# Renamed PSUM slot views, an inlined load counter, and reworked waits at the start of each channel block's aggregation in the criss-cross attention and whitening kernel

A Trainium2 kernel in raw Bass, reviewed for correctness before it was run.

## The reference

~~~python
import numpy as np
import jax
import jax.numpy as jnp
def _softmax(x, axis=-1):
    return jax.nn.softmax(x, axis=axis)
def _gelu(x):
    return jax.nn.gelu(x, approximate=True)
def _silu(x):
    return jax.nn.silu(x)
def _sigmoid(x):
    return jax.nn.sigmoid(x)
def _layernorm(x, axis=-1, eps=1e-5):
    m = jnp.mean(x, axis=axis, keepdims=True)
    v = jnp.var(x, axis=axis, keepdims=True)
    return (x - m) / jnp.sqrt(v + eps)
def _scatter_add(tgt, idx, src, axis=0):
    return tgt.at[idx].add(src)
def _segment_sum(src, seg, n):
    return jax.ops.segment_sum(src, seg, n)
kernel_name = 'mk_conv_seq_d2_conv_nchw512_d00502'
def setup_inputs(seed: int = 0):
    np.random.seed(seed)
    _w = jnp.asarray
    def _rec_inputs():
        import jax
        import jax.numpy as jnp
        _gk = jax.random.key(seed)
        x = -9.26e-05 + 0.9999 * jax.random.normal(jax.random.fold_in(_gk, 1), (8, 512, 96, 96), jnp.float32)
        return x
    x = _rec_inputs()
    def _L0_conv_setup():
        import jax, jax.numpy as jnp
        import numpy as np
        N, C, H, W = (8, 512, 96, 96)
        CQK = C // 8
        NEG = -1e+30
        key = jax.random.key(seed)
        ks = jax.random.split(key, 8)
        s = 0.02
        return {'x': jax.random.normal(ks[0], (N, C, H, W), dtype=jnp.float32), 'wq': jax.random.normal(ks[1], (CQK, C), dtype=jnp.float32) * s, 'bq': jax.random.normal(ks[2], (CQK,), dtype=jnp.float32) * s, 'wk': jax.random.normal(ks[3], (CQK, C), dtype=jnp.float32) * s, 'bk': jax.random.normal(ks[4], (CQK,), dtype=jnp.float32) * s, 'wv': jax.random.normal(ks[5], (C, C), dtype=jnp.float32) * s, 'bv': jax.random.normal(ks[6], (C,), dtype=jnp.float32) * s, 'gamma': jnp.float32(0.5)}
    _L0_conv_all = _L0_conv_setup()
    _L0_conv_in = {k: v for k, v in _L0_conv_all.items() if k in ('wq', 'bq', 'wk', 'bk', 'wv', 'bv', 'gamma', )}
    del _L0_conv_all
    def _L1_conv_setup():
        import jax, jax.numpy as jnp
        import numpy as np
        import jax.scipy.linalg as jsl
        EPS = 0.001
        GROUP_SIZE = 16
        key = jax.random.key(seed)
        x = jax.random.normal(key, (32, 512, 56, 56), dtype=jnp.float32)
        return {'x': x}
    _L1_conv_all = _L1_conv_setup()
    _L1_conv_in = {k: v for k, v in _L1_conv_all.items() if k in ()}
    del _L1_conv_all
    return {
        "x": x,
        "L0_conv_wq": _L0_conv_in["wq"],
        "L0_conv_bq": _L0_conv_in["bq"],
        "L0_conv_wk": _L0_conv_in["wk"],
        "L0_conv_bk": _L0_conv_in["bk"],
        "L0_conv_wv": _L0_conv_in["wv"],
        "L0_conv_bv": _L0_conv_in["bv"],
        "L0_conv_gamma": _L0_conv_in["gamma"],
    }
def reference(x, L0_conv_wq, L0_conv_bq, L0_conv_wk, L0_conv_bk, L0_conv_wv, L0_conv_bv, L0_conv_gamma):
    import jax
    import jax.numpy as jnp
    def _L0_conv_ref(x, wq, bq, wk, bk, wv, bv, gamma):
        import jax, jax.numpy as jnp
        import numpy as np
        N, C, H, W = (8, 512, 96, 96)
        CQK = C // 8
        NEG = -1e+30
        q = jnp.einsum('nchw,oc->nohw', x, wq) + bq[None, :, None, None]
        k = jnp.einsum('nchw,oc->nohw', x, wk) + bk[None, :, None, None]
        v = jnp.einsum('nchw,oc->nohw', x, wv) + bv[None, :, None, None]
        h, w = (q.shape[2], q.shape[3])
        e_row = jnp.einsum('ncyx,ncyi->niyx', q, k)
        e_col = jnp.einsum('ncyx,ncix->niyx', q, k)
        diag = jnp.eye(h, dtype=bool)[None, :, :, None]
        e_col = jnp.where(diag, NEG, e_col)
        energy = jnp.concatenate([e_row, e_col], axis=1)
        attn = jax.nn.softmax(energy, axis=1)
        a_row, a_col = (attn[:, :w], attn[:, w:])
        out = jnp.einsum('niyx,ncyi->ncyx', a_row, v) + jnp.einsum('niyx,ncix->ncyx', a_col, v)
        return gamma * out + x
    def _L1_conv_ref(x):
        import jax, jax.numpy as jnp
        import numpy as np
        import jax.scipy.linalg as jsl
        EPS = 0.001
        GROUP_SIZE = 16
        B, C, H, W = x.shape
        gs = GROUP_SIZE
        G = C // gs
        m = jnp.mean(x, axis=(0, 2, 3), keepdims=True)
        xn = x - m
        T = jnp.transpose(xn, (1, 0, 2, 3)).reshape(G, gs, -1)
        N = T.shape[-1]
        f_cov = jnp.einsum('gin,gjn->gij', T, T) / N
        eye = jnp.eye(gs, dtype=x.dtype)
        f_cov_shrinked = (1.0 - EPS) * f_cov + EPS * eye
        L = jnp.linalg.cholesky(f_cov_shrinked)
        Linv = jsl.solve_triangular(L, jnp.broadcast_to(eye, (G, gs, gs)), lower=True)
        dec = jnp.einsum('gij,gjn->gin', Linv, T)
        out = jnp.transpose(dec.reshape(C, B, H, W), (1, 0, 2, 3))
        return out
    def _gn(v, G=32, eps=1e-5):
        B_, C_, H_, W_ = v.shape
        g = v.reshape(B_, G, C_ // G, H_, W_)
        m = jnp.mean(g, axis=(2, 3, 4), keepdims=True)
        s = jnp.var(g, axis=(2, 3, 4), keepdims=True)
        return ((g - m) / jnp.sqrt(s + eps)).reshape(v.shape)
    def _ln_c(v, eps=1e-6):
        m = jnp.mean(v, axis=1, keepdims=True)
        s = jnp.var(v, axis=1, keepdims=True)
        return (v - m) / jnp.sqrt(s + eps)
    def _ln_t(v, eps=1e-5):
        m = jnp.mean(v, axis=-1, keepdims=True)
        s = jnp.var(v, axis=-1, keepdims=True)
        return (v - m) / jnp.sqrt(s + eps)
    def _to_tokens(v):
        B_, C_, H_, W_ = v.shape
        return v.reshape(B_, C_, H_ * W_).transpose(0, 2, 1)
    def _from_tokens(t, like):
        B_, C_, H_, W_ = like.shape
        return t.transpose(0, 2, 1).reshape(B_, C_, H_, W_)
    x = _L0_conv_ref(x, L0_conv_wq, L0_conv_bq, L0_conv_wk, L0_conv_bk, L0_conv_wv, L0_conv_bv, L0_conv_gamma)
    x = _L1_conv_ref(x)
    return x
_drawn_inputs = setup_inputs
def setup_inputs(seed=0):
    import zlib
    import numpy as np
    out = dict(_drawn_inputs(seed))
    spreads = {}
    factors = {'L0_conv_bq': 8.0, 'L0_conv_bk': 8.0, 'L0_conv_bv': 8.0}
    for name, (base, spread) in spreads.items():
        noise = np.random.default_rng([zlib.crc32(name.encode()), seed]).standard_normal(out[name].shape)
        drawn = base * np.exp(spread * noise) if base else spread * noise
        out[name] = jnp.asarray(drawn.astype(out[name].dtype))
    for name, factor in factors.items():
        out[name] = (out[name] * factor).astype(out[name].dtype)
    return out
~~~

## The kernel before

This version passed the check below.

Parts that the change does not touch are left out, as marked.

~~~python
from contextlib import ExitStack
import numpy as np
import concourse.bass as bass
from concourse import mybir
def criss_cross_whitening_kernel(nc, x, wq_t, bq, wk_t, bk, wv_t, bv, gamma, out):
    F32 = mybir.dt.float32
    F16 = mybir.dt.float16
    F32R = mybir.dt.float32r
    ALU = mybir.AluOpType
    ACT = mybir.ActivationFunctionType
    AX = mybir.AxisListType
    ds = bass.ds
    N, C, H, W = x.shape
    P = 128
    HW = H * W
    D = wq_t.shape[1]
    KC = C // P
    TP = 256
    NT = HW // TP
    SUB = TP // P
    TQ = 384
    NQ = HW // TQ
    QS = 6
    R = 8
    NG = H // R
    LS = 128
    RT = 4
    NTR = 2 * H // RT
    TB = 512
    NB = HW // TB
    SB = TB // P
    GS, EPS = 16, 0.001
    GROUPS = C // GS
    BPC = P // GS
    GC = 2 * P + 2
    HALF_TOP = 2.0 ** 15
    ATT_UP = 2.0 ** 14
    QP = 6
    PX = HW // QP
    assert NG % QP == 0 and NG // 4 == 3 and NG % 6 == 0 and NQ % QS == 0 and NB % 3 == 0 and NG % 3 == 0
    assert H == W and NT % 6 == 0 and NB % 2 == 0 and NG % 4 == 0 and H % R == 0 and KC % 2 == 0
    PAIR_V = 2 * NG
    PAIR_A = PAIR_V + NT
    PAIR_USES = PAIR_A + KC * 2 * NG
    READY_A = 2 * NG
    PAIR_READY = READY_A + KC * 2 * NG
    BANK_G = NTR
    BANK_USES = BANK_G + KC * NB
    UNITS = SUB * NT
    D_STAT = 8
    D_FAC = 10
    D_TURN = 12
    TPT = NTR // (NT - D_TURN)
    GE = 6
    V_FIRST = 2
    SUMS = 2 * NG // (D_STAT - V_FIRST)
    Y_PIECE = 3 * TB
    YP = HW // Y_PIECE
    RES = [range(0, YP - 2), range(YP - 2, YP - 1), range(YP - 1, YP)]
    BIASED = NT - V_FIRST + KC - 2
    SMALL = 6
    CHAIN0 = 5
    BOUNDS = 14
# ... lines 64 to 66 left out
    v_dram = nc.dram_tensor("v_dram", [N, KC, HW, 2, P], F16)
    y_dram = nc.dram_tensor("y_dram", [N, KC, P, HW], F32)
# ... lines 69 to 71 left out
    gram_dram = nc.dram_tensor("gram_dram", [C, GC], F32)
    wmat_dram = nc.dram_tensor("wmat_dram", [GROUPS, GS, GS], F32)
    wbias_dram = nc.dram_tensor("wbias_dram", [GROUPS, GS], F32)
    ctx = ExitStack()
    with ctx:
        def sb(name, shape):
            return ctx.enter_context(nc.sbuf_tensor(name, shape, F32))
        def sem(name):
            return ctx.enter_context(nc.semaphore(name))
# ... lines 81 to 83 left out
        wv_hi = ctx.enter_context(nc.sbuf_tensor("wv_hi", [P, KC, C], F32R))
        wv_lo = ctx.enter_context(nc.sbuf_tensor("wv_lo", [P, KC, C], F32R))
        xt = sb("xt", [P, 2, KC, TP])
        xs = ctx.enter_context(nc.sbuf_tensor("xs", [P, 2, 2, KC, P], F32R))
        vbuf = ctx.enter_context(nc.sbuf_tensor("vbuf", [P, 2 * R * 2 * P], F16))
        ytr = ctx.enter_context(nc.sbuf_tensor("ytr", [P, 2, SB, GC], F16))
# ... lines 90 to 113 left out
        bqk_abs = qk[:, 1, KC * C + P + C + KC * 2 * D:KC * C + P + C + KC * 2 * D + 1]
        def qk_line(part, o, l):
            grid = part[0:D, :].rearrange("p (y x) -> p y x", x=W)
            return grid[:, l, :] if o == 0 else grid[:, :, l]
        att_lines = att[0:H, :, :].rearrange("p o (l i) -> p (o l) i", i=H)
        att_parts = att[0:H, :, :].bitcast(F16).rearrange("p o (l h i) -> p (o l) h i", h=2, i=H)
        att4 = att[0:H, :, :].rearrange("p o (l i) -> p o l i", i=H)
        acc4 = qk[:, :, :].rearrange("p u (y x) -> p u y x", x=W)
        max_r, sum_r, max_c, sum_c, joint, fac_ct, fac_r, fac_c = (stat[0:H, i, :] for i in range(8))
        factor = stat[0:H, 6:8, :].rearrange("p o l -> p (o l)")
        shifted = stat[0:H, 8:10, :]
        bias_qk, gam = cst[:, 0:1], cst[:, 1:2]
        w_norm, bv_top = cst[:, 2:3], cst[:, 3:4]
        out_bias = cst[:, 8:12]
        v_up, v_down, y_up, y_down, y_down2, x_top, v_top, y_top, x_col = (cst[:, i:i + 1] for i in range(12, 21))
        qk_up, e_down, qk_top = (cst[:, i:i + 1] for i in range(21, 24))
        wqk_norm, bqk_sum = cst[:, 24:25], cst[:, 25:26]
        pair = ctx.enter_context(nc.psum_tensor("pair", [P, 2, 2, 512], F32))
        bank = ctx.enter_context(nc.psum_tensor("bank", [P, 2, 512], F32))
        gram_ps = ctx.enter_context(nc.psum_tensor("gram_ps", [P, 512], F32))
        stat_ps = ctx.enter_context(nc.psum_tensor("stat_ps", [P, 512], F32))
        agg_ps = [pair[:, 0, :, :], pair[:, 1, :, :], bank[:, :, :]]
        turn_ps = [bank[:, 0, :], bank[:, 1, :], stat_ps[:, :]]
        def agg_lines(v):
            return agg_ps[v].rearrange("p b (r i) -> p (b r) i", i=LS)[:, :, 0:H]
        consts_loaded = sem("consts_loaded")
        consts_made = sem("consts_made")
        weights_scaled = sem("weights_scaled")
        weights_hi = sem("weights_hi")
        weights_lo = sem("weights_lo")
        x_loaded = [sem(f"x_loaded{u}") for u in range(2)]
        xq_loaded = [sem(f"xq_loaded{u}") for u in range(QS)]
        xs_hi = sem("xs_hi")
        xs_lo = sem("xs_lo")
        unit_read = sem("unit_read")
        pair_ready = sem("pair_ready")
        pair_free = sem("pair_free")
        qk_ready = sem("qk_ready")
        qk_free = sem("qk_free")
        qk_high = sem("qk_high")
# ... lines 154 to 157 left out
        bank_high = sem("bank_high")
        bank_free = sem("bank_free")
        v_high = sem("v_high")
        x_seen = sem("x_seen")
# ... lines 162 to 195 left out
        FT = 2304
        FN = HW // FT
        FB = 384
        HFB = FT // FB // 2
# ... lines 200 to 218 left out
        def _(sp):
# ... lines 220 to 227 left out
            with sp.Fori(0, N) as n:
                def load_x(t, u):
                    sp.dma_start(xt[:, u, :, :], x_px[n, :, :, ds(t * TP, TP)]).then_inc(x_loaded[u], 16)
                for u in range(QS):
                    sp.wait_ge(pair_free, n * PAIR_USES + 2)
                    sp.dma_start(xq[:, u, :, :], x_px[n, :, :, u * TQ:(u + 1) * TQ]).then_inc(xq_loaded[u], 16)
                for a, b in ((1, 2), (2, NQ // QS)):
                    with sp.Fori(a, b) as j:
                        for u in range(QS):
                            sp.wait_ge(x_seen, n * NQ + j * QS + (u + 1 - QS))
                            sp.wait_ge(qk_ready, n * NQ + j * QS + (u + 1 - QS))
                            sp.dma_start(xq[:, u, :, :], x_px[n, :, :, ds((j * QS + u) * TQ, TQ)]).then_inc(xq_loaded[u], 16)
                    if a == 1:
                        for u in range(V_FIRST):
# ... lines 242 to 254 left out
                def fetch_v(cc, o, g, v):
                    sp.dma_start(vin[v][0:H, :, :], (v_rows, v_cols)[o][n, cc, :, ds((g * 4 + v) * R, R), :]).then_inc(v_loaded[v], 16)
                def load_residual(cc, p):
                    sp.wait_ge(bank_ready, n * BANK_USES + (BANK_G + (cc - 2) * NB + p * 3 + 5))
                    sp.wait_ge(y_stored[cc % 2][p], n * (KC // 2 * 16) + 32)
                    sp.dma_start(qk[:, cc % 2, p * Y_PIECE:(p + 1) * Y_PIECE],
# ... lines 261 to 313 left out
        def _(pool):
# ... lines 315 to 325 left out
            with pool.Fori(0, N) as n:
# ... lines 327 to 330 left out
                def stage(i, v):
                    pool.wait_ge(factors, n * 2 + 2)
                    pool.wait_ge(bank_ready, n * BANK_USES + i * TPT + (v + 1))
                    l = i * (TPT * RT) + v * RT
                    pool.tensor_tensor(pstage[:, v, :, :], att_lines[:, ds(l, RT), :],
# ... lines 336 to 340 left out
                with pool.Fori(0, NG) as g:
                    pool.wait_ge(exp_done, n * 2 * NG + g + (NG + 1))
                    cols = att4[:, 1, ds(g * R, R), :]
                    pool.tensor_tensor(cols, cols, off_diag[:, :].unsqueeze(1).broadcast_to([H, R, H]), ALU.mult).then_inc(masked, 1)
                with pool.Fori(V_FIRST // 2, D_TURN // 2) as j:
# ... lines 346 to 361 left out
        def _(act):
# ... lines 363 to 367 left out
                    act.sem_inc(y_stored[u][p], 16)
                act.sem_inc(out_stored[u], 16)
            act.sem_inc(fin_free[0], 2)
            act.wait_ge(weights_scaled, 1)
            nc.scalar.copy(wv_hi[:, :, :], wv_gam).then_inc(weights_hi, 1)
            nc.scalar.activation(wqk_abs, wqk[:, :, :], ACT.Abs)
            nc.scalar.activation(bqk_abs, bias_qk, ACT.Abs)
            nc.scalar.activation(wv_abs, wv_gam, ACT.Abs).then_inc(weights_abs, 1)
            with act.Fori(0, N) as n:
                def high_part(t, u, q, load):
                    act.wait_ge(x_loaded[u], n * (NT * 8) + load * 16)
                    act.wait_ge(unit_read, n * UNITS + t * SUB + (q + 3))
                    nc.scalar.copy(xs[:, q, 0, :, :], xt[:, u, :, q::SUB]).then_inc(xs_hi, 1)
                def split_next(t, u):
                    for q in range(SUB):
                        high_part(t + 1, 1 - u, q, load_of(t + 1, 1 - u))
                def load_of(t, u):
                    return t // 2 + 1
                def values_high(t, u, store):
                    act.wait_ge(unit_read, n * UNITS + t * SUB + (SUB + 4))
                    act.wait_ge(v_stored[u], n * (8 * NT) + store * 16 + 16)
                    nc.scalar.activation(vout[:, u, :, :, 0, :].rearrange("p k s c -> p s k c"),
                                         pair[:, u, :, :].rearrange("p s (k c) -> p s k c", c=P),
                                         ACT.Identity, scale=v_up).then_inc(v_high, 1)
                def store_v(t, u, place=PAIR_V):
                    act.wait_ge(pair_free, n * PAIR_USES + t + (place + 3))
                    act.dma_start(v_tile[n, ds(t * P, P), :, :],
                                  vout[:, u, :, :, :, :].rearrange("p k s h c -> p k (s h c)")).then_inc(v_stored[u], 16)
                def turned_high(i, v):
                    act.wait_ge(bank_ready, n * BANK_USES + i * TPT + (v + 3))
                    nc.scalar.activation(att_parts[:, ds(i * (TPT * RT) + v * RT, RT), 0, :],
                                         bank[0:H, v, 0:RT * H].rearrange("p (r i) -> p r i", i=H),
                                         ACT.Copy, scale=ATT_UP).then_inc(bank_high, 1)
                def residual(t, u):
                    for cc in range(2):
                        last = nc.scalar.activation(qk[:, cc, ds(t * TP, TP)], xt[:, u, cc, :], ACT.Identity,
                                                    bias=out_bias[:, cc:cc + 1])
                    last.then_inc(biased, 1)
                for a, b in ((0, NQ // 2 - 3), (NQ // 2 - 3, NQ // 2)):
                    with act.Fori(a, b) as j:
                        for u in range(2):
                            t = j * 2 + u
                            act.wait_ge(qk_ready, n * NQ + t + 1)
                            nc.scalar.activation(qk_raw[:, ds(t * TQ, TQ)], bank[:, u, 0:TQ], ACT.Identity,
                                                 bias=bias_qk).then_inc(qk_free, 1)
                    if a == 0:
                        for q in range(SUB):
                            high_part(0, 0, q, 1)
                def qk_parts(i):
                    nc.scalar.activation(qk_hi[:, i * PX:(i + 1) * PX], qk_raw[:, i * PX:(i + 1) * PX],
# ... lines 418 to 445 left out
                with act.Fori(0, 2 * NG) as g:
                    act.wait_ge(pair_free, n * PAIR_USES + g + (V_FIRST + 3))
                    flat = att[0:H, :, :].rearrange("p o i -> p (o i)")[:, ds(g * R * H, R * H)]
                    nc.scalar.activation(flat, flat, ACT.Exp, scale=e_down[0:H, :]).then_inc(exp_done, 1)
# ... lines 450 to 493 left out
                for cc in range(KC):
                    cu = cc % 2
                    if 0 < cc < KC - 1:
                        act.wait_ge(acc_loaded[1 - cu], n * (YP * 16) + YP * 16)
                        nc.scalar.activation(qk[:, 1 - cu, :], qk[:, 1 - cu, :], ACT.Identity,
                                             bias=out_bias[:, cc + 1:cc + 2]).then_inc(biased, 1)
                    for p in range(YP):
                        if p == 0:
                            act.wait_ge(pair_free, n * PAIR_USES + (PAIR_A + 2 + (cc + 1) * 2 * NG))
                        act.dma_start(y_dram[n, cc, :, p * Y_PIECE:(p + 1) * Y_PIECE],
                                      qk[:, cu, p * Y_PIECE:(p + 1) * Y_PIECE]).then_inc(y_stored[cu][p], 16)
                        for u in range(3):
                            act.wait_ge(bank_ready, n * BANK_USES + (BANK_G + cc * NB + p * 3 + u + 3))
                            act.wait_ge(ytr_free, n * (KC * NB) + (cc * NB + p * 3 + u + 1))
                            nc.scalar.activation(ytr_slots[u][:, :, 0:P], turn_ps[u].rearrange("p (s c) -> p s c", c=P),
                                                 ACT.Copy, scale=y_up).then_inc(bank_high, 1)
# ... lines 510 to 534 left out
        def _(dve):
# ... lines 536 to 557 left out
            with dve.Fori(0, N) as n:
                def values_low(t, u):
                    dve.wait_ge(v_high, n * NT + t + 1)
                    for q in range(SUB):
                        last = nc.vector.scalar_tensor_tensor(
                            vout[:, u, :, q, 1, :], pair[:, u, q, :].rearrange("p (k c) -> p k c", c=P), v_up,
                            vout[:, u, :, q, 0, :], ALU.mult, ALU.subtract)
                    last.then_inc(pair_free, 1)
                def turned_low(i, v):
                    dve.wait_ge(bank_high, n * BANK_USES + i * TPT + (v + 1))
                    l = i * (TPT * RT) + v * RT
                    nc.vector.scalar_tensor_tensor(
                        att_parts[:, ds(l, RT), 1, :], bank[0:H, v, 0:RT * H].rearrange("p (r i) -> p r i", i=H), ATT_UP,
                        att_parts[:, ds(l, RT), 0, :], ALU.mult, ALU.subtract).then_inc(bank_free, 1)
                def small(k, ins, base):
                    ins.then_inc(chain, 1)
                    dve.wait_ge(chain, n * (SMALL + BOUNDS) + (CHAIN0 + base + k))
                with dve.Fori(0, NQ // QS) as j:
                    for u in range(QS):
                        dve.wait_ge(xq_loaded[u], n * (NQ // QS * 16) + j * 16 + 16)
                        nc.vector.tensor_reduce(xmax[:, ds(j * QS + u, 1)], xq[:, u, :, :], AX.XY, ALU.max,
                                                apply_absolute_value=True).then_inc(x_seen, 1)
                dve.wait_ge(x_seen, n * NQ + NQ)
                nc.vector.tensor_reduce(x_col, xmax[:, :], AX.X, ALU.max).then_inc(bound_m, 1)
                dve.wait_ge(bound_t, n * 2 + 1)
                nc.vector.tensor_reduce(x_top[0:1, :], stat_ps[0:1, 0:P], AX.X, ALU.max).then_inc(bound_m, 1)
                dve.wait_ge(bound_t, n * 2 + 2)
                small(1, nc.vector.tensor_copy(x_top, stat_ps[:, P:P + 1]), 0)
                small(2, nc.vector.tensor_scalar(v_top, x_top, w_norm, 1e-20, ALU.mult, ALU.max), 0)
                small(3, nc.vector.tensor_scalar(qk_top, x_top, wqk_norm, bqk_sum, ALU.mult, ALU.add), 0)
                small(4, nc.vector.reciprocal(qk_up, qk_top), 0)
                small(5, nc.vector.tensor_scalar(qk_up, qk_up, HALF_TOP, None, ALU.mult), 0)
                small(6, nc.vector.tensor_scalar(e_down, qk_top, 1.0 / HALF_TOP, None, ALU.mult), 0)
                small(7, nc.vector.tensor_tensor(e_down, e_down, e_down, ALU.mult), 0)
                small(8, nc.vector.tensor_scalar(y_top, x_top, v_top, bv_top, ALU.add, ALU.add), 0)
                small(9, nc.vector.reciprocal(v_up, v_top), 0)
                small(10, nc.vector.reciprocal(y_up, y_top), 0)
                small(11, nc.vector.tensor_scalar(v_up, v_up, HALF_TOP, None, ALU.mult), 0)
                small(12, nc.vector.tensor_scalar(y_up, y_up, HALF_TOP, None, ALU.mult), 0)
                small(13, nc.vector.tensor_scalar(y_down, y_top, 1.0 / HALF_TOP, None, ALU.mult), 0)
                small(14, nc.vector.tensor_scalar(v_down, v_top, 1.0 / (HALF_TOP * ATT_UP), None, ALU.mult), 0)
                nc.vector.tensor_tensor(y_down2, y_down, y_down, ALU.mult).then_inc(bounds_done, 1)
                dve.wait_ge(qk_free, n * NQ + (NQ + 2))
                for t in range(V_FIRST):
                    for i in range(t * QP // V_FIRST, (t + 1) * QP // V_FIRST):
                        dve.wait_ge(qk_high, n * QP + (i + 1))
                        nc.vector.scalar_tensor_tensor(qk_lo[:, i * PX:(i + 1) * PX], qk_raw[:, i * PX:(i + 1) * PX], qk_up,
                                                       qk_hi[:, i * PX:(i + 1) * PX], ALU.mult, ALU.subtract).then_inc(qk_low, 1)
                    values_low(t, t % 2)
                for o in range(2):
                    mx = max_r if o == 0 else max_c
                    with dve.Fori(0, NG // GE) as g:
                        for u in range(GE + 1):
                            if u < GE:
                                dve.wait_ge(pair_ready, n * PAIR_READY + g * GE + (o * NG + u + 1))
                                nc.vector.tensor_reduce(mx[:, ds((g * GE + u) * R, R)], agg_lines((u + 2) % 3)[0:H], AX.X,
                                                        ALU.max).then_inc(group_max, 1)
                            if u > 0:
                                l = (g * GE + (u - 1)) * R
                                dve.wait_ge(group_max, n * 2 * NG + g * GE + (o * NG + u))
                                nc.vector.tensor_tensor(att4[:, o, ds(l, R), :], agg_lines((u + 1) % 3)[0:H],
                                                        mx[:, ds(l, R)].unsqueeze(2).broadcast_to([H, R, H]),
                                                        ALU.subtract).then_inc(pair_free, 1)
                for t in range(V_FIRST, D_STAT):
                    for e in range(SUMS):
                        o, g = divmod((t - V_FIRST) * SUMS + e, NG)
                        if o == 0:
                            dve.wait_ge(exp_done, n * 2 * NG + (g + 1))
                        else:
                            dve.wait_ge(masked, n * NG + (g + 1))
                        nc.vector.tensor_reduce((sum_r, sum_c)[o][:, g * R:(g + 1) * R], att4[:, o, g * R:(g + 1) * R, :],
                                                AX.X, ALU.add).then_inc(sums_done, 1)
                    values_low(t, t % 2)
                dve.wait_ge(stat_t, n * 2 + 1)
                max_ct, sum_ct, fac_ps = (stat_ps[0:H, i * H:(i + 1) * H] for i in range(3))
                small(1, nc.vector.tensor_tensor(joint, max_r, max_ct, ALU.max), BOUNDS)
# ... lines 634 to 637 left out
                small(3, nc.vector.tensor_tensor(fac_ct, sum_ct, shifted[:, 1, :], ALU.mult), BOUNDS)
                small(4, nc.vector.tensor_tensor(joint, fac_r, fac_ct, ALU.add), BOUNDS)
                small(5, nc.vector.reciprocal(joint, joint), BOUNDS)
                nc.vector.tensor_tensor(fac_ct, shifted[:, 1, :], joint, ALU.mult).then_inc(chain, 1)
# ... lines 642 to 652 left out
                            turned_low(j * 2 + u, v)
                nc.vector.memset(ytr_slots[2][:, :, 2 * P:GC], 1.0)
                for cc in range(KC):
                    cu = cc % 2
                    ready = 4 + NT - V_FIRST + max(cc - 1, 0)
                    for o in range(2):
                        with dve.Fori(0, NG // 3) as g:
                            if o == 0:
                                dve.wait_ge(biased, n * BIASED + ready)
                            else:
                                dve.wait_ge(pair_free, n * PAIR_USES + (PAIR_A + 2 + (2 * cc + 1) * NG))
                            for u in range(3):
                                dve.wait_ge(pair_ready, n * PAIR_READY + g * 3 + (READY_A + (2 * cc + o) * NG + u + 1))
                                l = (g * 3 + u) * R
                                dst = acc4[:, cu, ds(l, R), :] if o == 0 else acc4[:, cu, :, ds(l, R)].rearrange("p y r -> p r y")
                                nc.vector.scalar_tensor_tensor(dst, agg_lines(u), v_down, dst, ALU.mult, ALU.add).then_inc(pair_free, 1)
                    with dve.Fori(0, NB // 3) as j:
                        for u in range(3):
                            dve.wait_ge(bank_high, n * BANK_USES + j * 3 + (BANK_G + cc * NB + u + 1))
                            nc.vector.scalar_tensor_tensor(ytr_slots[u][:, :, P:2 * P], turn_ps[u].rearrange("p (s c) -> p s c", c=P),
                                                           y_up, ytr_slots[u][:, :, 0:P], ALU.mult, ALU.subtract).then_inc(bank_free, 1)
                    dve.wait_ge(ytr_free, n * (KC * NB) + ((cc + 1) * NB + 3))
                    nc.vector.scalar_tensor_tensor(gram_sb[:, cc, 2 * P:GC], gram_ps[:, 2 * P:GC], y_down,
                                                   gram_sb[:, cc, 2 * P:GC], ALU.mult, ALU.add)
                    nc.vector.scalar_tensor_tensor(gram_sb[:, cc, 0:2 * P], gram_ps[:, 0:2 * P], y_down2,
                                                   gram_sb[:, cc, 0:2 * P], ALU.mult, ALU.add).then_inc(gram_added, 1)
            steps[0] = CHAIN0 + N * (SMALL + BOUNDS)
            INV = 1.0 / (N * HW)
            dve.wait_ge(gram_in, 48 * BPC)
            link(nc.vector.tensor_tensor(g_cov, g_cov, g_low, ALU.add))
            link(nc.vector.tensor_tensor(g_cov, g_cov, g_low.rearrange("p i j -> p j i"), ALU.add))
            link(nc.vector.tensor_scalar(g_mean, g_sum, INV, None, ALU.mult))
            link(nc.vector.tensor_tensor(g_tmp, g_mean.unsqueeze(2).broadcast_to([GROUPS, GS, GS]),
# ... lines 686 to 691 left out
            link(nc.vector.tensor_scalar(g_tmp, g_eye, EPS, None, ALU.mult))
            link(nc.vector.tensor_tensor(g_aug[:, :, 0:GS], g_aug[:, :, 0:GS], g_tmp, ALU.add))
            link(nc.vector.tensor_copy(g_aug[:, :, GS:2 * GS], g_eye))
            for k in range(GS - 1):
# ... lines 696 to 707 left out
            link(nc.vector.tensor_tensor(g_tmp, g_wt.rearrange("p j i -> p i j"),
                                         g_mean.unsqueeze(1).broadcast_to([GROUPS, GS, GS]), ALU.mult))
            nc.vector.tensor_reduce(g_bias, g_tmp, AX.X, ALU.add, negate=True).then_inc(fact_made, 1)
            nc.vector.memset(wmat, 0.0).then_inc(wmat_zero, 1)
            dve.wait_ge(fact_in, 16 * (BPC + 1))
            with dve.Fori(0, N) as n:
                for cc in range(KC):
                    for f in range(FN):
                        u = f % 2
                        dve.wait_ge(out_stored[u], (n * (KC * FN // 2) + (cc * FN // 2 + f // 2 + 1)) * 16)
                        for b in range(HFB):
                            dve.wait_ge(fin_ready[1], n * (KC * FN * HFB) + ((cc * FN + f + 2) * HFB + b + 1))
                            nc.vector.tensor_scalar(fo[:, u, (2 * b + 1) * FB:(2 * b + 2) * FB],
                                                    pair[:, (f * HFB + b) % 2, 0, 0:FB],
                                                    wbias[:, cc:cc + 1], None, ALU.add).then_inc(fin_free[1], 1)
        @block.tensor
        def _(pe):
# ... lines 725 to 731 left out
            for k in range(KC):
                last = nc.tensor.matmul(stat_ps[:, 0:C], ones_sq, wv_abs[:, k, :], start=k == 0, stop=k == KC - 1)
            for k in range(KC):
                nc.tensor.matmul(gram_ps[:, 0:2 * D], ones_sq, wqk_abs[:, k, :], start=k == 0, stop=k == KC - 1)
            last = nc.tensor.matmul(gram_ps[:, 2 * D:2 * D + 1], ones_sq, bqk_abs, start=True, stop=True)
            last.then_inc(norm_ready, 1)
            with pe.Fori(0, N) as n:
                def project_v(t, u, place=PAIR_V):
                    pe.wait_ge(pair_free, n * PAIR_USES + t + (place + 1))
                    for q in range(SUB):
                        pe.wait_ge(xs_lo, n * UNITS + t * SUB + (q + 1))
                        terms = [(xs[:, q, a, k, :], w[:, k, :]) for k in range(KC)
                                 for a, w in ((1, wv_hi), (0, wv_lo), (0, wv_hi))]
                        for i, (lhs, rhs) in enumerate(terms):
                            last = nc.tensor.matmul(pair[:, u, q, :], lhs, rhs, start=i == 0, stop=i == len(terms) - 1)
                        last.then_inc(unit_read, 1)
                def project_qk(t, u, load):
                    pe.wait_ge(xq_loaded[u], n * (NQ // QS * 16) + load * 16)
                    pe.wait_ge(bank_free, n * BANK_USES + 2)
                    pe.wait_ge(qk_free, n * NQ + t + 1)
                    for k in range(KC):
                        last = nc.tensor.matmul(bank[:, u % 2, 0:TQ], wqk[:, k, :], xq[:, u, k, :], start=k == 0, stop=k == KC - 1)
                    last.then_inc(qk_ready, 1)
                with pe.Fori(0, NQ // QS - 1) as j:
                    for u in range(QS):
                        project_qk(j * QS + u, u, j + 1)
                for t in range(NQ - QS, NQ):
                    if t == NQ - 2:
                        pe.wait_ge(bound_m, n * 2 + 1)
                        nc.tensor.transpose(stat_ps[0:1, 0:P], x_col, ident[:, :]).then_inc(bound_t, 1)
                    if t == NQ - 1:
                        pe.wait_ge(bound_m, n * 2 + 2)
                        nc.tensor.matmul(stat_ps[:, P:P + 1], ones_row[:, :], x_top[0:1, :], start=True, stop=True).then_inc(bound_t, 1)
                    project_qk(t, t % QS, NQ // QS)
                pe.wait_ge(qk_free, n * NQ + (NQ + 2))
                for t in range(V_FIRST):
                    project_v(t, t % 2, 0)
                for e in range(2 * NG):
                    o, g = divmod(e, NG)
                    if e < NG and e % (NG // QP) == 0:
                        pe.wait_ge(qk_low, n * QP + (e // (NG // QP) + 1))
                        pe.wait_ge(keys_moved[e // (NG // QP)], n * 32 + 32)
                    pe.wait_ge(pair_free, n * PAIR_USES + (V_FIRST + e))
                    for r in range(R):
                        l = g * R + r
                        parts = ((qk_lo, k_hi), (qk_hi, k_lo), (qk_hi, k_hi))
                        for i, (q, k) in enumerate(parts):
                            last = nc.tensor.matmul(agg_lines((e + 2) % 3)[0:H, r, :], qk_line(q, o, l), qk_line(k, o, l), start=i == 0, stop=i == 2)
                    last.then_inc(pair_ready, 1)
                with pe.Fori(V_FIRST // 2, D_STAT // 2) as j:
                    for u in range(2):
                        project_v(j * 2 + u, u)
                pe.wait_ge(sums_done, n * 2 * NG + 2 * NG)
                nc.tensor.transpose(stat_ps[0:H, 0:H], max_c, ident[0:H, 0:H])
                nc.tensor.transpose(stat_ps[0:H, H:2 * H], sum_c, ident[0:H, 0:H]).then_inc(stat_t, 1)
                for t in range(D_STAT, D_FAC):
                    project_v(t, t % 2)
                pe.wait_ge(chain, n * (SMALL + BOUNDS) + (CHAIN0 + BOUNDS + 6))
                nc.tensor.transpose(stat_ps[0:H, 2 * H:3 * H], fac_ct, ident[0:H, 0:H]).then_inc(stat_t, 1)
                for t in range(D_FAC, D_TURN):
                    project_v(t, t % 2)
                with pe.Fori(0, (NT - D_TURN) // 2) as j:
                    for u in range(2):
                        project_v(j * 2 + (D_TURN + u), u)
                        for v in range(TPT):
                            pe.wait_ge(staged, n * NTR + j * (2 * TPT) + (u * TPT + v + 1))
                            pe.wait_ge(bank_free, n * BANK_USES + j * (2 * TPT) + (u * TPT + v + 1))
                            for r in range(RT):
                                last = nc.tensor.transpose(bank[0:H, v, r * H:(r + 1) * H], pstage[:, v, r, :], ident[0:H, 0:H])
                            last.then_inc(bank_ready, 1)
                with pe.Fori(0, KC // 2) as cp:
                    for cu in range(2):
                        for a in range(2 * NG):
                            o, g = divmod(a, NG)
                            v = g % 4
                            if a == 0:
                                pe.wait_ge(bank_free, n * BANK_USES + (NTR // 2 + 2))
                            pe.wait_ge(v_loaded[v], n * (KC * NG // 2 * 16) + cp * (NG * 16) + (cu * (NG // 2) + a // 4 + 1) * 16)
                            if a < 3:
                                pe.wait_ge(pair_free, n * PAIR_USES + cp * (4 * NG) + (PAIR_A + cu * 2 * NG + min(a + 1, 2)))
                                if a == 2:
                                    pe.wait_ge(bank_free, n * BANK_USES + cp * (2 * NB) + (BANK_G + cu * NB + 2))
                            else:
                                pe.wait_ge(pair_free, n * PAIR_USES + cp * (4 * NG) + (PAIR_A + cu * 2 * NG + a))
                            for r in range(R):
                                for i, (vh, ah) in enumerate(((1, 0), (0, 1), (0, 0))):
                                    last = nc.tensor.matmul(agg_lines(a % 3)[:, r, :],
                                                            vin[v][0:H, r, vh * P:(vh + 1) * P],
                                                            att_parts[:, a * R + r, ah, :], start=i == 0, stop=i == 2)
                            last.then_inc(pair_ready, 1)
                        def turn(b):
                            if b == 0:
                                pe.wait_ge(pair_free, n * PAIR_USES + cp * (4 * NG) + (PAIR_A + 2 + (cu + 1) * 2 * NG))
                            pe.wait_ge(bank_free, n * BANK_USES + cp * (2 * NB) + (BANK_G + cu * NB + max(b, 2)))
                            for s in range(SB):
                                last = nc.tensor.transpose(turn_ps[b % 3][:, s * P:(s + 1) * P],
                                                           qk[:, cu, (b * SB + s) * P:(b * SB + s + 1) * P], ident[:, :])
                            last.then_inc(bank_ready, 1)
                        def products(b):
                            if b == 0:
                                pe.wait_ge(gram_added, n * KC + cp * 2 + (cu + 1))
                            pe.wait_ge(bank_free, n * BANK_USES + cp * (2 * NB) + (BANK_G + cu * NB + b + 3))
                            for s in range(SB):
                                nc.tensor.matmul(gram_ps[:, 0:GC], ytr_slots[b % 3][:, s, 0:P], ytr_slots[b % 3][:, s, :],
                                                 start=b == 0 and s == 0, stop=False, skip_group_check=True)
                                last = nc.tensor.matmul(gram_ps[:, 2 * P:GC], ytr_slots[b % 3][:, s, P:2 * P], ytr_slots[b % 3][:, s, 2 * P:GC],
                                                        start=False, stop=b == NB - 1 and s == SB - 1, skip_group_check=True)
                            last.then_inc(ytr_free, 1)
                        turn(0)
                        turn(1)
                        for b in range(NB):
                            if b + 2 < NB:
                                turn(b + 2)
                            products(b)
            pe.sem_inc(fin_ready[1], 2 * HFB)
            pe.wait_ge(fact_in, 16 * (BPC + 1))
            with pe.Fori(0, N) as n:
                for cc in range(KC):
                    for f in range(FN):
                        u = f % 2
                        pe.wait_ge(fy_loaded[u], (n * (KC * FN // 2) + (cc * FN // 2 + f // 2 + 1)) * 16)
                        for b in range(HFB):
                            for e, dst in enumerate((bank[:, (f * HFB + b) % 2, 0:FB], pair[:, (f * HFB + b) % 2, 0, 0:FB])):
                                pe.wait_ge(fin_free[e], n * (KC * FN * HFB) + ((cc * FN + f) * HFB + b + 1))
                                nc.tensor.matmul(dst, wmat[:, cc, :], fy[:, u, (2 * b + e) * FB:(2 * b + e + 1) * FB],
                                                 start=True, stop=True).then_inc(fin_ready[e], 1)
def kernel(**inputs):
# ... lines 859 to 871 left out
    args = [nc.dram_tensor(name, a.shape, mybir.dt.from_np(a.dtype), kind="ExternalInput").ap()
            for name, a in arrays.items()]
    out = nc.dram_tensor("out", arrays["x"].shape, mybir.dt.float32, kind="ExternalOutput")
# ... lines 875 to 878 left out
~~~

## The change

The change tidies the kernel and simplifies how the tensor engine enters the aggregation of attention and values. The three-slot PSUM view is renamed `pair_ps` / `pair_lines`, and the small helper `load_of` is folded into its caller. The first three groups of each channel block now share one rule: both `pair` slots and the `bank` slot must be drained, and all attention lines must be turned, before the first product is issued.

~~~diff
--- before.py
+++ after.py
@@ -131,12 +131,12 @@
         pair = ctx.enter_context(nc.psum_tensor("pair", [P, 2, 2, 512], F32))
         bank = ctx.enter_context(nc.psum_tensor("bank", [P, 2, 512], F32))
         gram_ps = ctx.enter_context(nc.psum_tensor("gram_ps", [P, 512], F32))
         stat_ps = ctx.enter_context(nc.psum_tensor("stat_ps", [P, 512], F32))
-        agg_ps = [pair[:, 0, :, :], pair[:, 1, :, :], bank[:, :, :]]
+        pair_ps = [pair[:, 0, :, :], pair[:, 1, :, :], bank[:, :, :]]
         turn_ps = [bank[:, 0, :], bank[:, 1, :], stat_ps[:, :]]
-        def agg_lines(v):
-            return agg_ps[v].rearrange("p b (r i) -> p (b r) i", i=LS)[:, :, 0:H]
+        def pair_lines(v):
+            return pair_ps[v].rearrange("p b (r i) -> p (b r) i", i=LS)[:, :, 0:H]
         consts_loaded = sem("consts_loaded")
         consts_made = sem("consts_made")
         weights_scaled = sem("weights_scaled")
         weights_hi = sem("weights_hi")
@@ -379,11 +379,9 @@
                     act.wait_ge(unit_read, n * UNITS + t * SUB + (q + 3))
                     nc.scalar.copy(xs[:, q, 0, :, :], xt[:, u, :, q::SUB]).then_inc(xs_hi, 1)
                 def split_next(t, u):
                     for q in range(SUB):
-                        high_part(t + 1, 1 - u, q, load_of(t + 1, 1 - u))
-                def load_of(t, u):
-                    return t // 2 + 1
+                        high_part(t + 1, 1 - u, q, (t + 1) // 2 + 1)
                 def values_high(t, u, store):
                     act.wait_ge(unit_read, n * UNITS + t * SUB + (SUB + 4))
                     act.wait_ge(v_stored[u], n * (8 * NT) + store * 16 + 16)
                     nc.scalar.activation(vout[:, u, :, :, 0, :].rearrange("p k s c -> p s k c"),
@@ -609,14 +607,14 @@
                     with dve.Fori(0, NG // GE) as g:
                         for u in range(GE + 1):
                             if u < GE:
                                 dve.wait_ge(pair_ready, n * PAIR_READY + g * GE + (o * NG + u + 1))
-                                nc.vector.tensor_reduce(mx[:, ds((g * GE + u) * R, R)], agg_lines((u + 2) % 3)[0:H], AX.X,
+                                nc.vector.tensor_reduce(mx[:, ds((g * GE + u) * R, R)], pair_lines((u + 2) % 3)[0:H], AX.X,
                                                         ALU.max).then_inc(group_max, 1)
                             if u > 0:
                                 l = (g * GE + (u - 1)) * R
                                 dve.wait_ge(group_max, n * 2 * NG + g * GE + (o * NG + u))
-                                nc.vector.tensor_tensor(att4[:, o, ds(l, R), :], agg_lines((u + 1) % 3)[0:H],
+                                nc.vector.tensor_tensor(att4[:, o, ds(l, R), :], pair_lines((u + 1) % 3)[0:H],
                                                         mx[:, ds(l, R)].unsqueeze(2).broadcast_to([H, R, H]),
                                                         ALU.subtract).then_inc(pair_free, 1)
                 for t in range(V_FIRST, D_STAT):
                     for e in range(SUMS):
@@ -664,9 +662,9 @@
                             for u in range(3):
                                 dve.wait_ge(pair_ready, n * PAIR_READY + g * 3 + (READY_A + (2 * cc + o) * NG + u + 1))
                                 l = (g * 3 + u) * R
                                 dst = acc4[:, cu, ds(l, R), :] if o == 0 else acc4[:, cu, :, ds(l, R)].rearrange("p y r -> p r y")
-                                nc.vector.scalar_tensor_tensor(dst, agg_lines(u), v_down, dst, ALU.mult, ALU.add).then_inc(pair_free, 1)
+                                nc.vector.scalar_tensor_tensor(dst, pair_lines(u), v_down, dst, ALU.mult, ALU.add).then_inc(pair_free, 1)
                     with dve.Fori(0, NB // 3) as j:
                         for u in range(3):
                             dve.wait_ge(bank_high, n * BANK_USES + j * 3 + (BANK_G + cc * NB + u + 1))
                             nc.vector.scalar_tensor_tensor(ytr_slots[u][:, :, P:2 * P], turn_ps[u].rearrange("p (s c) -> p s c", c=P),
@@ -775,9 +773,9 @@
                     for r in range(R):
                         l = g * R + r
                         parts = ((qk_lo, k_hi), (qk_hi, k_lo), (qk_hi, k_hi))
                         for i, (q, k) in enumerate(parts):
-                            last = nc.tensor.matmul(agg_lines((e + 2) % 3)[0:H, r, :], qk_line(q, o, l), qk_line(k, o, l), start=i == 0, stop=i == 2)
+                            last = nc.tensor.matmul(pair_lines((e + 2) % 3)[0:H, r, :], qk_line(q, o, l), qk_line(k, o, l), start=i == 0, stop=i == 2)
                     last.then_inc(pair_ready, 1)
                 with pe.Fori(V_FIRST // 2, D_STAT // 2) as j:
                     for u in range(2):
                         project_v(j * 2 + u, u)
@@ -804,19 +802,18 @@
                         for a in range(2 * NG):
                             o, g = divmod(a, NG)
                             v = g % 4
                             if a == 0:
-                                pe.wait_ge(bank_free, n * BANK_USES + (NTR // 2 + 2))
+                                pe.wait_ge(bank_free, n * BANK_USES + (BANK_G + 2))
                             pe.wait_ge(v_loaded[v], n * (KC * NG // 2 * 16) + cp * (NG * 16) + (cu * (NG // 2) + a // 4 + 1) * 16)
                             if a < 3:
-                                pe.wait_ge(pair_free, n * PAIR_USES + cp * (4 * NG) + (PAIR_A + cu * 2 * NG + min(a + 1, 2)))
-                                if a == 2:
-                                    pe.wait_ge(bank_free, n * BANK_USES + cp * (2 * NB) + (BANK_G + cu * NB + 2))
+                                pe.wait_ge(pair_free, n * PAIR_USES + cp * (4 * NG) + (PAIR_A + cu * 2 * NG + 2))
+                                pe.wait_ge(bank_free, n * BANK_USES + cp * (2 * NB) + (BANK_G + cu * NB + 2))
                             else:
                                 pe.wait_ge(pair_free, n * PAIR_USES + cp * (4 * NG) + (PAIR_A + cu * 2 * NG + a))
                             for r in range(R):
                                 for i, (vh, ah) in enumerate(((1, 0), (0, 1), (0, 0))):
-                                    last = nc.tensor.matmul(agg_lines(a % 3)[:, r, :],
+                                    last = nc.tensor.matmul(pair_lines(a % 3)[:, r, :],
                                                             vin[v][0:H, r, vh * P:(vh + 1) * P],
                                                             att_parts[:, a * R + r, ah, :], start=i == 0, stop=i == 2)
                             last.then_inc(pair_ready, 1)
                         def turn(b):
~~~

## The check

The check is the build for the chip, then a run in the instruction-level simulator with its race detector on. The run must end, and the outputs must be finite and agree with the reference within bounds. The ways it can end:

A. it passes
B. a data race: two accesses to the same memory (SBUF, PSUM or DRAM) that nothing orders, a PSUM bank conflict among them
C. a semaphore race: a wait that different increments can meet, or an increment or clear that is not ordered with a wait and can change what the wait sees
D. deadlock or hang: instructions wait on each other for ever, whether the build finds the cycle, the simulator stops, or the run times out
E. NaN or inf turns up in an output or on the way
F. wrong values: finite, but they differ from the reference by more than the check allows
G. a read of memory that was never written or still holds another tile's data, or an access out of bounds
H. the build refuses the kernel: no space, an operand or instruction that the hardware rules do not allow, or a check of the builder such as low-precision accumulation
I. the chip stops the program with an error

## The review, before the run

**Sizes.** H = W = 96, HW = 9216, NT = 36, NG = 12, NTR = 48, TPT = 2, NB = 18, KC = 4. This gives PAIR_V = 24, PAIR_A = 60, PAIR_USES = 156, BANK_G = 48 and BANK_USES = 120. Waits such as `n * BANK_USES + 2` and `t + place + 1` imply that `bank_free` and `pair_free` both start at 2.

**First `bank_free` wait, the main risk.** It rises from `NTR // 2 + 2` = 26 to `BANK_G + 2` = 50.
- Per image, `turned_low` increments `bank_free` once per (i, v). With 24 × 2 calls that is 48 increments, so 2 + 48 = 50 is reached exactly.
- Each call needs `bank_high` from `turned_high`, which needs `bank_ready` from PE transposes. All of those transposes precede the `cp` loop in PE order.
- DVE issues every `turned_low` before its own aggregation loop, so nothing on that path needs `pair_ready` from a = 0 or a = 1. No cycle arises.
- The next images add 48 + 72 = 120 = BANK_USES, so the base stays aligned.

**`pair_free` for a < 3.** The target is now `PAIR_A + cu * 2 * NG + 2` for all three groups; a = 0 formerly used +1.
- At cc = 0 the target is 62. The initial 2, 24 energy groups and 36 `values_low` calls give 62. The last `values_low` (t = 35) depends on PE only for work that PE has already issued.
- At cc > 0, `turn(0)` of the previous channel block already waited for `PAIR_A + 2 + (cu + 1) * 2 * NG`, the same number. The wait is met on arrival. Across cp, 4·NG = 48 matches two blocks of 24.

**Second `bank_free` wait, moved from a = 2 to every a < 3.** The target is `cp * (2 * NB) + (BANK_G + cu * NB + 2)`.
- At cc = 0 it is 50, as above.
- At cc = 1 it is 68. `products(17)` of block 0 waited for 48 + 17 + 3 = 68, so it is already met. The same holds at cc = 2 (86) and cc = 3 (104).

**Slot reuse.** a = 0, 1 and 2 write `pair[:, 0]`, `pair[:, 1]` and `bank`. Every new wait is at least as strong as the old one at the same a. For a ≥ 3, `PAIR_A + cu * 2 * NG + a` means a − 2 groups are drained, so group a − 3 is out of its slot. That line is unchanged. No new overlap of PE writes with DVE or ScalarE reads of a bank can appear.

**`att_parts`.** ScalarE writes the high half and DVE the low half of each line. PE reads them after `bank_free` reaches 50, which follows both through `bank_high`. This is stronger than before, since all 192 lines are ready at a = 0.

**SP loads.** `v_loaded` is still waited with the same counts. Delaying a = 0 can hold back refills of `vin`. PE has by then issued every projection, so every x tile was already loaded; remaining value and turn work does not need those refills.

**Inlined counter.** `load_of(t + 1, 1 - u)` returned `(t + 1) // 2 + 1`, and the new argument is the same expression. Both `x_loaded` targets are unchanged.

**Rename.** The shown uses are the DVE max, subtract and accumulate plus two PE matmuls, and all were renamed. The views, dtypes, shapes and `start`/`stop` flags are the same.

**Numerics and memory.** No operand or order of accumulation changes. No new buffer appears. The extra waits are a few instructions per block.

**Least trust.** The omitted ScalarE stretch around `split_next` could still call the removed `load_of`, which would be a NameError at build. Nothing shown suggests it: the only visible call was in `split_next`, and the first load uses the literal 1. Second is the a = 0 wait on 50, closed by the count of 48 turns.

Chances: A 94%, B 1%, C 1%, D 2%, E 0%, F 0.5%, G 0%, H 1.5%, I 0%.

Forecast: A

## The result

The version passed the check.

## Why

**The first `bank_free` wait can be met, with nothing to spare.** The start value of 2 is inferred from `pe.wait_ge(bank_free, n * BANK_USES + 2)` in `project_qk`. `turned_low` adds 1 per call. There are 24 × 2 = 48 calls per image, so the semaphore stands at 50 plus the image base. The new target `n * BANK_USES + (BANK_G + 2)` is exactly that. What the shown waits on that path need from the tensor engine is transposes that stand earlier in its program.

A target one higher would hang. The next `bank_free` increment is in the `ytr_slots` loop of the vector engine, which stands after its aggregation loop. The tensor engine would wait at a = 0 for `bank_free` 51. The vector engine would wait earlier in its own order, on `pair_ready` for that first group. That variant is not run.

**The rise from 26 to 50 is smaller than it looks.** The last turn already waits for `j * (2 * TPT) + (u * TPT + v + 1)` = 44 + 4 = 48. Old 26 was therefore met on arrival, and the new wait adds at most the last two drains. In the first channel block it also equals the second wait, `BANK_G + cu * NB + 2` = 50. By count one of the two is redundant there; leaving one out is not run.

**`pair_free` at a < 3.** The sum is 2 + 24 energy groups + 36 value tiles = 62 = `PAIR_A + 2`. Both `pair` slots are then drained before a = 0 and a = 1 overwrite them. Had the three groups used the `else` form, a = 0 would wait for 60. By itself that guarantees value tiles only up to t = 33, while tile 34 lies in `pair[:, 0]`; whether the `bank_free` wait would cover tile 34 depends on the vector engine's order in lines left out. A target of 63 would need a group of this block drained first, which is a hang. Neither is run.

**Later channel blocks.** The targets are 86, 110 and 134 for `pair_free`, and 68, 86 and 104 for `bank_free`. `turn(0)` of the block before waited for the same `pair_free` numbers. `products(17)` of the block before waited for `BANK_G + cu * NB + 20`, which gives the same `bank_free` numbers. Moving the second wait from a = 2 to every a < 3 therefore holds nothing up there.

**From a = 3 on** the target `PAIR_A + cu * 2 * NG + a` is unchanged. It means a − 2 groups drained, so group a − 3 has left the slot that a takes. The per-image totals, 156 for `pair_free` and 48 + 72 = 120 for `bank_free`, are also unchanged, so later images stay aligned.

**Attention lines.** The tensor engine reads `att_parts` only after `bank_free` reaches 50. By then the scalar engine's high halves and the vector engine's low halves are written, because `turned_low` waits on `bank_high`.

**The renames and the inlined counter** keep the same expressions. The build traces every called function, so the pass shows that no call to `load_of` or `agg_lines` was left in the traced program.

**What the evidence does not settle.** There is one pass of each version and no run with a wait removed. The start values and part of the scalar, vector and DMA programs are in lines left out.

## On a chip

The Trainium skill's page on PSUM says that two engines on one bank and quadrant at once raise a collision error and corrupt data, and here counted semaphore waits such as these keep them apart. The order is the same on a chip by the code's counts, but no chip run is shown. What the later start of a = 0 costs in time is not shown either; by count it is at most the last few drains before each image's first block.

## The review in hindsight

The forecast of A was right. The deciding step was working the new target out to 50 and matching it against 2 + 48 `turned_low` increments, then noting that "DVE issues every `turned_low` before its own aggregation loop". That closed the main new way to hang. The second sound step was finding the same numbers already waited for by `turn(0)` and `products(17)` of the block before, which disposes of blocks 1 to 3.

One shorter argument was left unused. The last turn already waits for `bank_free` 48, so the old 26 had no effect and raising it to 50 adds two drains at most. In the first block the two `bank_free` waits are also the same number. Leaving that argument unused does not weaken the verdict.

The doubt about a remaining `load_of` call was fairly placed on lines left out, and the pass settles it for the traced program.

## What to carry to other kernels

When a wait's target is raised, add up the increments that stand before it in every engine's program order, start value included, and see whether the new target is within that sum. A target equal to the sum can be met if none of those increments depends on work behind the wait; one more, supplied only by work behind the wait, is a hang. Then look for an earlier wait on the same semaphore in the same engine: it often shows how much the change really adds. When a wait moves earlier or covers more groups, check each loop trip: here the first block of each image was the one where it could still hold the engine up.
